# A change to a kernel

A Trainium2 kernel in raw Bass. Each change is traced through the code before it is run; then its result is given, and at the end why.

## The inputs

From the reference program:

~~~python
kernel_name = 'mk_macaron_d1_jaxref_r8_a8f6b9'
_drawn_inputs = setup_inputs
def setup_inputs(seed: int=0):
    np.random.seed(seed)
    _w = jnp.asarray
    def _L0_attn_setup():
        import jax, jax.numpy as jnp
        import numpy as np
        B, L = (2, 512)
        D_MODEL, D_INNER, D_STATE, D_CONV, DT_RANK = (128, 256, 16, 4, 64)
        EPS = 1e-05
        key = jax.random.key(seed)
        ks = jax.random.split(key, 8)
        s = lambda k, shape, scale=0.02: jax.random.normal(k, shape, jnp.float32) * scale
        A_init = jnp.tile(jnp.arange(1, D_STATE + 1, dtype=jnp.float32), (D_INNER, 1))
        return {'x': jax.random.normal(ks[0], (B, L, D_MODEL), jnp.float32), 'W_in': s(ks[1], (D_MODEL, 2 * D_INNER)), 'conv_w': s(ks[2], (D_INNER, D_CONV), 0.2), 'conv_b': jnp.zeros((D_INNER,), jnp.float32), 'W_x': s(ks[3], (D_INNER, DT_RANK + 2 * D_STATE)), 'W_dt': s(ks[4], (DT_RANK, D_INNER), 0.1), 'b_dt': jnp.full((D_INNER,), -4.6, jnp.float32), 'A_log': jnp.log(A_init), 'D_skip': jnp.ones((D_INNER,), jnp.float32), 'W_out': s(ks[5], (D_INNER, D_MODEL)), 'ln_g': jnp.ones((D_MODEL,), jnp.float32), 'ln_b': jnp.zeros((D_MODEL,), jnp.float32)}
    _L0_attn_in = _L0_attn_setup()
    def _L0_ffn_setup():
        import jax, jax.numpy as jnp
        import numpy as np
        B, S, DIM, FFN, E = (4, 256, 128, 512, 8)
        key = jax.random.key(seed)
        k0, k1, k2, k3 = jax.random.split(key, 4)
        scale = 0.02
        return {'hidden_states': jax.random.normal(k0, (B, S, DIM), jnp.float32), 'router_w': jax.random.normal(k1, (DIM, E), jnp.float32) * scale, 'router_b': jnp.zeros((E,), jnp.float32), 'w1': jax.random.normal(k2, (E, DIM, 2 * FFN), jnp.float32) * scale, 'w2': jax.random.normal(k3, (E, FFN, DIM), jnp.float32) * scale}
    _L0_ffn_in = _L0_ffn_setup()
    _d = {'L0_attn_x': _L0_attn_in['x'], 'L0_attn_W_in': _L0_attn_in['W_in'], 'L0_attn_conv_w': _L0_attn_in['conv_w'], 'L0_attn_conv_b': _L0_attn_in['conv_b'], 'L0_attn_W_x': _L0_attn_in['W_x'], 'L0_attn_W_dt': _L0_attn_in['W_dt'], 'L0_attn_b_dt': _L0_attn_in['b_dt'], 'L0_attn_A_log': _L0_attn_in['A_log'], 'L0_attn_D_skip': _L0_attn_in['D_skip'], 'L0_attn_W_out': _L0_attn_in['W_out'], 'L0_attn_ln_g': _L0_attn_in['ln_g'], 'L0_attn_ln_b': _L0_attn_in['ln_b'], 'L0_ffn_router_w': _L0_ffn_in['router_w'], 'L0_ffn_router_b': _L0_ffn_in['router_b'], 'L0_ffn_w1': _L0_ffn_in['w1'], 'L0_ffn_w2': _L0_ffn_in['w2']}
    _x0 = _d['L0_attn_x']
    _d['L0_attn_x'] = jax.random.normal(jax.random.fold_in(jax.random.key(seed), 1), (2, 1024, 128), dtype=_x0.dtype)
    del _x0
    return _d
def setup_inputs(seed=0):
    import zlib
    import numpy as np
    out = dict(_drawn_inputs(seed))
    spreads = {'L0_attn_conv_b': (0.0, 0.1),
     'L0_attn_b_dt': (-4.599999904632568, 0.6),
     'L0_attn_D_skip': (1.0, 0.2),
     'L0_attn_ln_g': (1.0, 0.2),
     'L0_attn_ln_b': (0.0, 0.1),
     'L0_ffn_router_b': (0.0, 0.8)}
    factors = {'L0_attn_W_x': 8.0,
     'L0_attn_W_dt': 8.0,
     'L0_attn_A_log': 8.0,
     'L0_ffn_router_w': 8.0,
     'L0_ffn_w1': 8.0,
     'L0_ffn_w2': 8.0}
    for name, (base, spread) in spreads.items():
        noise = np.random.default_rng([zlib.crc32(name.encode()), seed]).standard_normal(out[name].shape)
        drawn = base * np.exp(spread * noise) if base else spread * noise
        out[name] = jnp.asarray(drawn.astype(out[name].dtype))
    for name, factor in factors.items():
        out[name] = (out[name] * factor).astype(out[name].dtype)
    return out
~~~

## The kernel

This version passes the check below. Parts that the changes do not touch are left out, as marked.

~~~python
from contextlib import ExitStack
import concourse.bass as bass
from concourse import mybir
ALU = mybir.AluOpType
ACT = mybir.ActivationFunctionType
AX = mybir.AxisListType
F32 = mybir.dt.float32
BF16 = mybir.dt.bfloat16
I32 = mybir.dt.int32
U32 = mybir.dt.uint32
P = 128
EPS = 1e-5
GROUP = 4
def macaron_kernel(nc, x_in, W_in, conv_w, conv_b, W_x, W_dt, b_dt, A_log, D_skip, W_out, ln_g, ln_b,
                   router_w, router_b, w1, w2, out):
    B, L, D = x_in.shape
    N = B * L
    NT = N // P
    NG = NT // GROUP
# ... lines 20 to 24 left out
    S = A_log.shape[1]
# ... lines 26 to 28 left out
    CH = 512
    NC = N // CH
    CPB = L // CH
# ... lines 32 to 35 left out
    RW = D + 4
    PROB, RSTD, SHIFT = D, D + 1, D + 2
# ... lines 38 to 44 left out
    assert D == P and NH == 2 and E == 8 and 2 * S == 32 and SLOT_TILES % 2 == 1
    with ExitStack() as ctx:
# ... lines 47 to 52 left out
        x_rows = nc.dram_tensor("x_rows", (N, D), F32).ap()
# ... lines 54 to 72 left out
        w2_sb = sb("w2_sb", [P, E * FC * D])
# ... lines 74 to 79 left out
        W_out_sb = sb("W_out_sb", [P, NH, D])
# ... lines 81 to 86 left out
        ln_g_sb = sb("ln_g_sb", [P, D])
        ln_b_sb = sb("ln_b_sb", [P, D])
        x_tok = sb("x_tok", [P, NT, RW])
        xn_tok = sb("xn_tok", [P, NT * D])
# ... lines 91 to 95 left out
        std = sb("std", [P, NT])
        var_sb = sb("var_sb", [P, NT])
        eps_sb = sb("eps_sb", [P, 1])
        rstd_try = sb("rstd_try", [P, NT])
        rstd_fix = sb("rstd_fix", [P, NT])
# ... lines 101 to 103 left out
        rstd, shift = x_tok[:, :, RSTD], x_tok[:, :, SHIFT]
# ... lines 105 to 135 left out
        phase = sb("phase", [P, NH * B * (PAD + L) + 16 * CH])
# ... lines 137 to 150 left out
        xs_sb, xsn_sb, xsT_sb, w1_tile, gate_sb, u_sb, ys_sb, lanes, tiles1, tiles2 = carve(
            (P, XS_RING, RW), (P, NORM_RING, D), (P, TURN_RING, P), (P, W1_RING, 2 * F), (P, 2, F), (P, U_RING, F),
            (P, YS_RING, D),
# ... lines 154 to 157 left out
        xc_pre, _, soft_early = carve(
            (P, NH, B, PAD + L), (P, (8 + SCALED_RING) * CPB * CH - NH * B * (PAD + L)), (P, CPB, NH, CH))
# ... lines 160 to 175 left out
        loaded_x = [sem(f"loaded_x{g}") for g in range(NG)]
# ... lines 177 to 183 left out
        pool_step = sem("pool_step")
# ... lines 185 to 203 left out
        x_back = [sem(f"x_back{g}") for g in range(NG)]
        FF = [ffn_sems("ffn0", 0), ffn_sems("ffn1", 1)]
        FF[0].update({n: sem(f"ffn0_{n}") for n in ("router_psum", "router_ready")})
# ... lines 207 to 219 left out
        def x_row(j):
            return x_tok[:, j, 0:D]
        def norm_variance(dve, s, src, arrives, tiles):
            for j in range(tiles.start, tiles.stop):
                if arrives and j % GROUP == 0:
                    signal, count = arrives[j // GROUP]
# ... lines 226 to 228 left out
        def norm_spread(dve, s, last, tiles):
# ... lines 230 to 234 left out
            chain(dve, nc.vector.scalar_tensor_tensor(out=diff, in0=diff, scalar=D / 4.0, in1=diff, op0=ALU.mult,
# ... lines 236 to 241 left out
        def norm_rstd(dve, s, tiles, turn):
            fix, guess, variance = rstd_fix[:, tiles], rstd_try[:, tiles], var_sb[:, tiles]
            dve.wait_ge(s["var_ready"], turn)
            nc.vector.tensor_scalar(variance, spread[:, tiles], 1.0 / D, EPS, ALU.mult, ALU.add)
            dve.wait_ge(s["std_ready"], turn)
            chain(dve, nc.vector.reciprocal(guess, std[:, tiles]))
# ... lines 248 to 256 left out
        def normalise_vector(s, src, j):
            nc.vector.tensor_scalar(xn_tok[:, j * D:(j + 1) * D], src(j), x_tok[:, j, RSTD:RSTD + 1],
                                    x_tok[:, j, SHIFT:SHIFT + 1], ALU.mult, ALU.add).then_inc(s["xn_even"], 1)
        def normalise_scalar(s, src, j):
            nc.scalar.activation(xn_tok[:, j * D:(j + 1) * D], src(j), ACT.Identity, bias=x_tok[:, j, SHIFT:SHIFT + 1],
                                 scale=x_tok[:, j, RSTD:RSTD + 1]).then_inc(s["xn_odd"], 1)
        def deviation(act, s, tiles=ALL, turn=1):
            act.wait_ge(s["var_ready"], turn)
            nc.scalar.activation(std[:, tiles], spread[:, tiles], ACT.Sqrt, bias=eps_sb[:, 0:1], scale=1.0 / D
# ... lines 266 to 273 left out
        def pool_chain(pool, instruction):
            pool_count[0] += 1
            instruction.then_inc(pool_step, 1)
            pool.wait_ge(pool_step, pool_count[0])
        by_token = "(j p) d -> p j d"
        def wait_scattered(sp, f):
            for k in range(YS_RING):
                sp.wait_ge(f["ys_stored"][k], f["ys_before"][k] + 16 * ((SLOT_TILES - 1 - k) // YS_RING + 1))
        def store_rows(sp, f):
            sp.wait_ge(f["row_ready"], 1)
            for g in range(0, NG, 2):
                store_group(nc.sync, f, g)
        def store_group(engine, f, g):
            engine.dma_start(token_rows[g * CH:(g + 1) * CH, :].rearrange(by_token, p=P),
                             x_tok[:, g * GROUP:(g + 1) * GROUP, :]).then_inc(f["row_stored"], 16)
        def ys_bank(t):
            return psum[:, 6 - t % 2, 0:D]
        def xsT_bank(t):
            return psum[:, 7 - 3 * (t % 2), 0:P]
        def ffn_gpsimd(pool, f, into):
# ... lines 294 to 305 left out
            pool.wait_ge(f["row_stored"], 16 * NG)
# ... lines 307 to 313 left out
        def ffn_vector(dve, f, arrives):
# ... lines 315 to 338 left out
            nc.vector.tensor_scalar(x_tok[:, :, PROB], expo_sum[:], 0.5, None, ALU.mult).then_inc(f["row_ready"], 1)
# ... lines 340 to 365 left out
            for g in range(NG):
                pairs = slice(g * GROUP // 2, (g + 1) * GROUP // 2)
                nc.vector.tensor_tensor(at_lane[:, pairs], by_pairs(slot_parts[:, 1, g * GROUP:(g + 1) * GROUP], P),
                                        lane_number[:].unsqueeze(1).broadcast_to([P, GROUP // 2, P, 2]),
# ... lines 370 to 410 left out
            def give(t):
# ... lines 412 to 415 left out
                nc.vector.scalar_tensor_tensor(out=ys_sb[:, t % YS_RING, :], in0=ys_bank(t),
                                               scalar=xs_sb[:, t % XS_RING, PROB:PROB + 1],
                                               in1=xs_sb[:, t % XS_RING, 0:D], op0=ALU.mult, op1=ALU.add
# ... lines 419 to 434 left out
        def ffn_scalar(act, f, centred):
# ... lines 436 to 439 left out
            for g in range(NG):
                act.wait_ge(f["xT_psum"], g + 1)
                nc.scalar.copy(xnT[:, g * CH:(g + 1) * CH], psum[:, g, :]).then_inc(f["xT_ready"], 1)
# ... lines 443 to 450 left out
            for g in range(1, NG, 2):
                store_group(nc.scalar, f, g)
            def norm(t):
# ... lines 454 to 457 left out
                nc.scalar.activation(xsn_sb[:, t % NORM_RING, :], xs[:, 0:D], ACT.Identity, bias=xs[:, SHIFT:SHIFT + 1],
# ... lines 459 to 481 left out
        def ffn_tensor(pe, f, arrives):
# ... lines 483 to 487 left out
            def turn_x(g):
                if arrives:
                    pe.wait_ge(arrives[g], 16)
                else:
                    pe.wait_ge(M["x_ready"], GROUP * (g + 1))
                for k in range(GROUP):
                    last = nc.tensor.transpose(psum[:, g, k * P:(k + 1) * P], x_row(g * GROUP + k), ident[:])
                last.then_inc(f["xT_psum"], 1)
            def score(g):
                pe.wait_ge(f["xT_ready"], g + 1)
                if arrives and g == 0:
                    pe.wait_ge(f["router_ready"], 1)
                for j in range(g * GROUP, (g + 1) * GROUP):
                    nc.tensor.matmul(psum[:, 4, j * E:(j + 1) * E], xnT[:, j * P:(j + 1) * P], router_c[:],
                                     start=True, stop=True).then_inc(f["logits_psum"], 1)
            turn_x(0)
            turn_x(1)
            if arrives:
                keep_warm(3, 7)
                turn_x(2)
                score(0)
                keep_warm(2, 7)
                turn_x(3)
                score(1)
            else:
                score(0)
                score(1)
                keep_warm(6, 7)
                turn_x(2)
                turn_x(3)
            score(2)
            score(3)
            pe.wait_ge(f["chosen_ready"], 1)
            pe.wait_ge(consts_ready, 1)
            flat = chosen[:].rearrange("p e j -> p (e j)")
            nc.tensor.matmul(psum[:, 6, 0:E * NT], ones[:], flat, start=True, stop=True).then_inc(f["prefix_psum"], 1)
            nc.tensor.matmul(psum[:, 5, 0:E * NT], before_less[:], flat, start=True, stop=True).then_inc(f["prefix_psum"], 1)
            pe.wait_ge(f["at_tile_ready"], 1)
            for j in range(NT):
                pe.wait_ge(f["at_lane_ready"], j // GROUP + 1)
                i, k = divmod(j, 2)
                own_and_head = (at_lane[:, i, :, k], 7), (at_lane[:, i, 0:1, k].broadcast_to([P, P]), 6)
                for lanes_of, bank in own_and_head:
                    last = nc.tensor.matmul(psum[:, bank, 0:2 * SLOT_TILES], lanes_of,
                                            at_tile[:, :, i, :, k],
                                            start=(j == 0), stop=(j == NT - 1))
            last.then_inc(f["info_psum"], 1)
            keep_warm(9, 0)
            pe.wait_ge(f["token_row_ready"], 1)
            keep_warm(11, 0)
            pe.wait_ge(f["tile_expert_ready"], 1)
            def turn(t):
                pe.wait_ge(f["xsn_ready"], t + 1)
                if t >= 2:
                    pe.wait_ge(f["xsT_ready"], t - 1)
                nc.tensor.transpose(xsT_bank(t), xsn_sb[:, t % NORM_RING, :], ident[:]).then_inc(f["xsT_psum"], 1)
            def hidden(t, part):
                k = t % 2
                if part == 0:
                    pe.wait_ge(f["xsT_ready"], t + 1)
                    pe.wait_ge(f["w1_ready"], t + 1)
                if t >= 2:
                    pe.wait_ge(f["u_ready" if part else "gate_ready"], t - 1)
                for c in range(FC):
                    last = nc.tensor.matmul(psum[:, 2 * k + part, c * P:(c + 1) * P],
                                            w1_tile[:, t % W1_RING, part * F + c * P:part * F + (c + 1) * P],
                                            xsT_sb[:, t % TURN_RING, :], start=True, stop=True)
                last.then_inc(f["h_g" if part else "h_a"], 1)
            def down(t):
                e = nc.tensor.value_load(tile_expert[0:1, t:t + 1], min_val=0, max_val=E - 1)
                pe.wait_ge(f["u_ready"], t + 1)
                if t >= 2:
                    pe.wait_ge(f["ys_ready"], t - 1)
                for c in range(FC):
                    last = nc.tensor.matmul(ys_bank(t), u_sb[:, t % U_RING, c * P:(c + 1) * P],
                                            w2_sb[:, ds(e * (FC * D) + c * D, D)], start=(c == 0), stop=(c == FC - 1))
                last.then_inc(f["ys_psum"], 1)
            turn(0)
            for t in range(SLOT_TILES - 1):
                hidden(t, 0)
                if not t:
                    turn(1)
                hidden(t, 1)
                if t + 2 < SLOT_TILES:
                    turn(t + 2)
                if t >= LAG:
                    down(t - LAG)
            hidden(SLOT_TILES - 1, 0)
            down(SLOT_TILES - 3)
            hidden(SLOT_TILES - 1, 1)
            down(SLOT_TILES - 2)
            down(SLOT_TILES - 1)
        with nc.Block() as block:
            @block.sync
            def _(sp):
                sp.dma_start(router_sb[:], router_w).then_inc(loaded_small, 16)
                sp.dma_start(router_b_sb[:], router_b.partition_broadcast(P)).then_inc(loaded_small, 16)
                for g in range(NG):
                    sp.dma_start(x_tok[:, g * GROUP:(g + 1) * GROUP, 0:D],
                                 x_in.rearrange("b l d -> (b l) d")[g * CH:(g + 1) * CH, :].rearrange(by_token, p=P)
                                 ).then_inc(loaded_x[g], 16)
                for e in range(E):
                    if e == EARLY_EXPERTS:
                        store_rows(sp, FF[0])
                        sp.wait_ge(loaded_w[0], 32 * EARLY_EXPERTS)
                        sp.sem_inc(experts_landed, EARLY_EXPERTS)
                        sp.wait_ge(xs_loaded[2], 16)
                    half = loaded_w[e >= EARLY_EXPERTS]
                    sp.dma_start(w1_sb[:, e * 2 * F:(e + 1) * 2 * F], w1[e]).then_inc(half, 16)
                    sp.dma_start(w2_sb[:, e * FC * D:(e + 1) * FC * D].rearrange("p (c d) -> p c d", c=FC),
                                 w2[e].rearrange("(c p) d -> p c d", p=P)).then_inc(half, 16)
                sp.wait_ge(loaded_w[1], 32 * (E - EARLY_EXPERTS))
                sp.sem_inc(experts_landed, E - EARLY_EXPERTS)
                for dst, src in (
                        (W_in_sb[:], W_in), (W_dt_sb[0:R, :], W_dt), (W_dt_sb[BC:BC + 1, :], b_dt.unsqueeze(0)),
                        (W_out_sb[:], W_out.rearrange("(h p) d -> p h d", p=P)),
                        (W_x_sb[:], W_x.rearrange("(h p) r -> p h r", p=P)),
                        (conv_w_sb[:], conv_w.rearrange("(h p) k -> p h k", p=P)),
                        (A_sb[:], A_log.rearrange("(h p) s -> p h s", p=P)),
                        *((t[:, h:h + 1], v[h * P:(h + 1) * P].unsqueeze(1)) for h in range(NH)
                          for t, v in ((conv_b_sb, conv_b), (D_skip_sb, D_skip))),
                        (ln_g_sb[:], ln_g.partition_broadcast(P)), (ln_b_sb[:], ln_b.partition_broadcast(P))):
                    sp.dma_start(dst, src).then_inc(loaded_m, 16)
                sp.wait_ge(M["zeros_ready"], 1)
                for b in range(B):
                    for half in range(2):
                        states = slice(half * S // 2, (half + 1) * S // 2)
                        sp.dma_start(B_diag[b, states].rearrange("s j (p n) -> (s j p) n", p=P).rearrange(
                            "(p r) n -> p (r n)", p=P), dt[:, 0, :]).then_inc(M["diag_clear"], 16)
                wait_scattered(sp, FF[0])
                for g in range(NG):
                    sp.dma_start(x_tok[:, g * GROUP:(g + 1) * GROUP, 0:D],
                                 x_rows[g * CH:(g + 1) * CH, :].rearrange(by_token, p=P)
                                 ).then_inc(x_back[g], 16)
            @block.gpsimd
            def _(pool):
                pool_chain(pool, nc.gpsimd.memset(ident[:], 0.0))
                nc.gpsimd.affine_select(out=ident[:], in_=ident[:], compare_op=ALU.not_equal, fill=1.0, base=0,
                                        pattern=[[-1, P]], channel_multiplier=1).then_inc(ident_ready, 1)
                pool.wait_ge(ident_ready, 1)
                nc.gpsimd.tensor_scalar(centre[:], ident[:], -1.0 / D, None, ALU.add).then_inc(centre_ready, 1)
                nc.gpsimd.memset(x_tok[:, :, SHIFT + 1:RW], 0.0)
                nc.gpsimd.memset(eps_sb[:], EPS)
                pool_chain(pool, nc.gpsimd.memset(ones[:], 1.0))
                pool_chain(pool, nc.gpsimd.affine_select(out=earlier[:], in_=ones[:], compare_op=ALU.is_ge,
                                                         fill=0.0, base=-1, pattern=[[1, P]],
                                                         channel_multiplier=-1))
                pool_chain(pool, nc.gpsimd.tensor_tensor(before_less[:], earlier[:], ones[:], ALU.subtract))
                nc.gpsimd.iota(expert_iota_i[:], [[0, NT], [1, E]], base=0, channel_multiplier=0)
                nc.gpsimd.iota(tile_base_i[:], [[P, SLOT_TILES]], base=0, channel_multiplier=0)
                lane_number_i = dt[:, 1, 0:2 * P].bitcast(I32).rearrange("p (m k) -> p m k", k=2)
                tile_number_i = dt[:, 0, 0:2 * SLOT_TILES].bitcast(I32).rearrange("p (t k) -> p t k", k=2)
                nc.gpsimd.iota(lane_number_i, [[1, P], [0, 2]], base=0, channel_multiplier=0)
                nc.gpsimd.iota(tile_number_i, [[1, SLOT_TILES], [0, 2]], base=0, channel_multiplier=0)
                nc.gpsimd.iota(token_tile_i[:], [[P, NT]], base=0, channel_multiplier=0)
                pool_chain(pool, nc.gpsimd.iota(partition_i[:], [[0, 1]], base=0, channel_multiplier=1))
                nc.gpsimd.tensor_copy(lane_number[:], lane_number_i)
                nc.gpsimd.tensor_copy(tile_number[:], tile_number_i)
                nc.gpsimd.tensor_copy(tile_base[:], tile_base_i[:])
                nc.gpsimd.tensor_copy(token_tile[:], token_tile_i[:])
                nc.gpsimd.tensor_copy(partition[:], partition_i[:])
                pool_chain(pool, nc.gpsimd.tensor_copy(expert_eighth[:], expert_iota_i[:]))
                nc.gpsimd.tensor_scalar(expert_eighth[:], expert_eighth[:], 1.0 / E, None, ALU.mult)
                nc.gpsimd.memset(minus_big[:], -BIG)
                pool_chain(pool, nc.gpsimd.memset(scan_keep[:], 1.0))
                nc.gpsimd.memset(scan_keep[:, :, 0:1], 0.0).then_inc(consts_ready, 1)
                nc.gpsimd.memset(dt[:, 0, :], 0.0).then_inc(M["zeros_ready"], 1)
                ffn_gpsimd(pool, FF[0], x_rows)
            @block.vector
            def _(dve):
                landed = [(loaded_x[g], 16) for g in range(NG)]
                norm_statistics(dve, FF[0], x_row, landed)
                ffn_vector(dve, FF[0], landed)
            @block.scalar
            def _(act):
                ffn_scalar(act, FF[0], True)
            @block.tensor
            def _(pe):
                pe.wait_ge(ident_ready, 1)
                keep_warm(8, 4)
                ffn_tensor(pe, FF[0], loaded_x)
        chunk = [slice(c * CH, (c + 1) * CH) for c in range(NC)]
        batch = [slice(b * L, (b + 1) * L) for b in range(B)]
        def two_banks(at):
            return psum[:, at:at + 2, :].rearrange("p k t -> p (k t)")
        SLOTS = 2
        dBx_bank = [two_banks(2 * (1 - slot)) for slot in range(SLOTS)]
        Y_AT = 2 * SLOTS
        y_bank = [two_banks(Y_AT + 2 * q) for q in range(CPB)]
        yzT = xc
        yzT_bank = [dBx_bank[0], dBx_bank[0], y_bank[0], y_bank[1]]
        O_PARTS = [(0, GROUP), (GROUP, GROUP), (2 * GROUP, GROUP), (3 * GROUP, 2), (NT - 2, 2)]
        def o_rows(j, count=1):
            bank = Y_AT + 1 if j >= NT - 2 else j // GROUP
            return psum[:, bank, j % GROUP * D:(j % GROUP + count) * D]
        SKIP_BEHIND = range(8, 8 + 2 * TB, 2)
        LAST = 2
        UNITS = [(b, s, h) for b in range(B) for s in range(S) for h in range(NH)]
        PAIRS = [(b, s) for b in range(B) for s in range(S)]
        K = len(UNITS)
        KB = K // B
        def centre_W_out(dve):
            chain(dve, nc.vector.tensor_reduce(W_mean[:], W_out_sb[:], AX.X, ALU.add))
            chain(dve, nc.vector.tensor_scalar(W_mean[:], W_mean[:], 1.0 / D, None, ALU.mult))
            nc.vector.tensor_tensor(W_out_sb[:], W_out_sb[:], W_mean[:].unsqueeze(2).broadcast_to([P, NH, D]),
                                    ALU.subtract).then_inc(M["W_centred"], 1)
        EARLY_STATES = 3
        def diagonal(b, states, t):
            first = B_diag[b, states.start, t, 0:1]
            return bass.AP(first.tensor, first.offset, [[P + 1, P], [2 * P * P, states.stop - states.start], [1, 1]])
        def recurrence_sync(sp):
            def store_C(b):
                for c in range(b * CPB, (b + 1) * CPB):
                    sp.wait_ge(M["bc_ready"], c + 1)
                    sp.dma_start(c_rows[:, chunk[c]], proj_sb[R + S:BC, c, :]).then_inc(M["c_stored"][b], 16)
            def store_diagonals(b, states):
                sp.wait_ge(M["B_cols_ready"], b + 1)
                for t in range(DIAG_TILES):
                    sp.dma_start(diagonal(b, states, t), B_cols[:, b * TB + ACT_TILES + t, states],
                                 allow_slow_non_contiguous=True).then_inc(M["diag_stored"][b], 16)
            def load_diagonals(j):
                b, s = PAIRS[j]
                stores = 1 if b or s < EARLY_STATES else 2
                sp.wait_ge(M["diag_stored"][b], 16 * DIAG_TILES * stores)
                if j == 2:
                    sp.wait_ge(M["dtxT_psum"], CPB)
# ... lines 714 to 736 left out
        def recurrence_gpsimd(pool):
# ... lines 738 to 746 left out
            for b in range(B):
                rows = x_tok[:, batch_tiles[b], 0:D]
                nc.gpsimd.tensor_tensor(rows, rows, ln_b_sb[:].unsqueeze(1).broadcast_to([P, TB, D]),
# ... lines 750 to 768 left out
        def hold_turned(c, turned):
            nc.scalar.wait_ge(M["dtxT_psum"], c + 1)
            nc.scalar.copy(dtxT[:, c * GROUP:(c + 1) * GROUP, :].rearrange("p j m -> p (j m)"), turned
# ... lines 772 to 777 left out
        def turn_B(b, turned):
            nc.tensor.wait_ge(M["bc_ready"], CPB * (b + 1))
            for j in range(TB):
                c, q = divmod(b * TB + j, GROUP)
# ... lines 782 to 784 left out
        def turn_dtx(c, turned):
            nc.tensor.wait_ge(M["dtx_ready"], c + 1)
            for j in range(GROUP):
# ... lines 788 to 791 left out
        def recurrence_vector(dve):
            def gate(g):
                b, q = divmod(g, CPB)
                dve.wait_ge(M["summed"], KB * (b + 1))
                rows = silu_z[:, g * GROUP:(g + 1) * GROUP, :].rearrange("p j m -> p (j m)")
                nc.vector.tensor_tensor(rows, y_bank[q], rows, ALU.mult).then_inc(M["yz_ready"], 1)
            for k in range(K):
# ... lines 799 to 808 left out
                if k == 1:
                    dve.wait_ge(M["dtxT_psum"], CPB + 1)
                    nc.vector.tensor_copy(dtxT[:, CPB * GROUP:(CPB + 1) * GROUP, :].rearrange("p j m -> p (j m)"),
# ... lines 812 to 820 left out
            def scale_part(part):
                first, count = O_PARTS[part]
                dve.wait_ge(M["o_squared"], first + count)
                rows = xn_tok[:, first * D:(first + count) * D].rearrange("p (j d) -> p j d", d=D)
                nc.vector.tensor_tensor(rows, o_rows(first, count).rearrange("p (j d) -> p j d", d=D),
                                        ln_g_sb[:].unsqueeze(1).broadcast_to([P, count, D]), ALU.mult
                                        ).then_inc(M["o_scaled"], 1)
            def rstd_of_o(b):
                tiles = batch_tiles[b]
                fix, guess, variance = rstd_fix[:, tiles], rstd_try[:, tiles], var_sb[:, tiles]
                nc.vector.tensor_scalar(variance, o_sum[:, tiles], 1.0 / D, EPS, ALU.mult, ALU.add)
                dve.wait_ge(M["o_std_ready"], b + 1)
                chain(dve, nc.vector.reciprocal(guess, std[:, tiles]))
# ... lines 834 to 838 left out
            def add_rows(b):
                dve.wait_ge(M["x_plus_b"], b + 1)
                dve.wait_ge(M["o_scaled"], 2 if b == 0 else len(O_PARTS))
                for j in range(b * TB, (b + 1) * TB):
                    nc.vector.scalar_tensor_tensor(out=x_row(j), in0=xn_tok[:, j * D:(j + 1) * D],
# ... lines 844 to 854 left out
            row_stats(range(0, GROUP))
            scale_part(2)
            row_stats(range(GROUP, TB))
# ... lines 858 to 861 left out
            norm_spread(dve, FF[1], row_stats(range(TB, NT)), ALL)
            norm_rstd(dve, FF[1], ALL, 1)
            ffn_vector(dve, FF[1], None)
        def recurrence_scalar(act):
# ... lines 866 to 885 left out
            def hold_yzT(g):
                act.wait_ge(M["yzT_psum"], g + 1)
                nc.scalar.copy(yzT[:, :, chunk[g]].rearrange("p h (j t) -> p j h t", t=P),
                               yzT_bank[g].rearrange("p (j h t) -> p j h t", j=GROUP, h=NH)
                               ).then_inc(M["yzT_ready"], 1)
            def squares(part):
                first, count = O_PARTS[part]
                act.wait_ge(M["o_psum"], part + 1)
                for j in range(first, first + count):
                    nc.scalar.activation(dt[:, 0, j * D:(j + 1) * D], o_rows(j), ACT.Square,
                                         accum_out=o_sum[:, j:j + 1]).then_inc(M["o_squared"], 1)
            def o_deviation(b):
                act.wait_ge(M["o_squared"], TB * (b + 1))
                nc.scalar.activation(std[:, batch_tiles[b]], o_sum[:, batch_tiles[b]], ACT.Sqrt, bias=eps_sb[:, 0:1],
                                     scale=1.0 / D).then_inc(M["o_std_ready"], 1)
# ... lines 901 to 929 left out
            ffn_scalar(act, FF[1], False)
        def recurrence_tensor(pe):
# ... lines 932 to 956 left out
                    pe.wait_ge(M["yz_ready"], b * CPB)
                if k >= K - LAST:
                    pe.wait_ge(M["hC_last"], k - K + LAST + 1)
                else:
                    pe.wait_ge(M["hC_ready"], k + 1)
                for t in range(TB):
                    mm = nc.tensor.matmul(y_at(t, h), hC[:, k % HC_RING, t * P:(t + 1) * P], ident[:], is_transpose=True,
                                          start=not s and not h and t % 2 == 0, stop=k % KB == KB - 1 and t % 2 == 1)
                mm.then_inc(M["summed"], 1)
            def skip(b, t):
                for h in range(NH):
                    nc.tensor.matmul(y_at(t, h), xc[:, h, b * L + t * P:b * L + (t + 1) * P], D_diag[:, h, :],
                                     start=False, stop=False)
            def turn_yz(g):
                pe.wait_ge(M["yz_ready"], g + 1)
                if g < CPB:
                    pe.wait_ge(M["scan_done"], K - SLOTS + 1)
                if g == 1:
                    pe.wait_ge(M["yzT_ready"], 1)
                for j in range(GROUP):
                    for h in range(NH):
                        at = (j * NH + h) * P
                        last = nc.tensor.transpose(yzT_bank[g][:, at:at + P], silu_z[:, g * GROUP + j, h * P:(h + 1) * P],
                                                   ident[:])
                last.then_inc(M["yzT_psum"], 1)
            def project(c):
                pe.wait_ge(M["yzT_ready"], c + 1)
                if not c:
                    pe.wait_ge(M["W_centred"], 1)
                    pe.wait_ge(M["scan_done"], K)
                for j in range(c * GROUP, (c + 1) * GROUP):
                    for h in range(NH):
                        mm = nc.tensor.matmul(o_rows(j), yzT[:, h, j * P:(j + 1) * P], W_out_sb[:, h, :],
                                              start=(h == 0), stop=(h == NH - 1))
                    if any(j + 1 == first + count for first, count in O_PARTS):
                        mm.then_inc(M["o_psum"], 1)
            pe.wait_ge(M["dt_ready"], 1)
            keep_warm(4, 2)
            turn_dtx(0, turned_bank[0])
            pe.wait_ge(M["dt_ready"], 2)
            keep_warm(4, 4)
            turn_dtx(1, turned_bank[1])
            pe.wait_ge(M["dtxT_ready"], 1)
            turn_B(1, B_bank[1])
            keep_warm(12, 3)
            pe.wait_ge(M["B_cols_ready"], B)
            inject(0)
            pe.wait_ge(M["dt_ready"], 4)
            inject(1)
            turn_dtx(2, turned_bank[2])
            for k in range(K):
                if k + SLOTS < K and k != KB + 2:
                    inject(k + SLOTS)
                if k == KB + 1:
                    inject(k + 1 + SLOTS)
                if k == 0:
                    pe.wait_ge(M["dtxT_ready"], 2)
                    turn_dtx(3, turned_bank[3])
                if k == 1:
                    pe.wait_ge(M["dtxT_ready"], NC - 1)
                    pe.wait_ge(M["dtxT_dve"], 1)
                if k == K - LAST - 1:
                    turn_yz(0)
                if k == K - LAST:
                    turn_yz(1)
                if k >= 1:
                    add(k - 1)
                    if (k - 1) % KB in SKIP_BEHIND:
                        skip((k - 1) // KB, SKIP_BEHIND.index((k - 1) % KB))
            add(K - 1)
            project(0)
            project(1)
            turn_yz(2)
            turn_yz(3)
            project(2)
            project(3)
            ffn_tensor(pe, FF[1], None)
        v_banks = [psum[:, 2 * ((c + 1) % NC):2 * ((c + 1) % NC) + NH, :] for c in range(NC)]
        B_bank = [psum[:, 1, :], psum[:, 2, :]]
        turned_bank = [v_banks[c].rearrange("p h t -> p (h t)") for c in (0, 1, 2, 1)]
        XN_VECTOR, XN_SCALAR = (0, 2, 3, 5, 7), (1, 4, 6)
        HALF = NT // B
        batch_tiles = [slice(b * HALF, (b + 1) * HALF) for b in range(B)]
        with nc.Block() as block:
            @block.sync
            def _(sp):
                recurrence_sync(sp)
                store_rows(sp, FF[1])
                wait_scattered(sp, FF[1])
            @block.gpsimd
            def _(pool):
                nc.gpsimd.memset(W_dt_sb[R:BC, :], 0.0).then_inc(M["pads_clear"], 1)
                pool.wait_ge(M["pads_clear"], 1)
                nc.gpsimd.memset(xc_pre[:, :, :, 0:PAD], 0.0).then_inc(M["pads_clear"], 1)
                pool.wait_ge(M["pads_clear"], 2)
                pool.wait_ge(M["z_psum"], NC)
                nc.gpsimd.memset(proj_sb[BC:BC + 1, :, :], 1.0).then_inc(M["pads_clear"], 1)
                pool.wait_ge(M["pads_clear"], 3)
                for c in range(CPB, NC):
                    pool.wait_ge(M["dt_ready"], c + 1)
                    times_x(nc.gpsimd, c)
                recurrence_gpsimd(pool)
                ffn_gpsimd(pool, FF[1], out.rearrange("b l d -> (b l) d"))
            @block.vector
            def _(dve):
                dve.wait_ge(loaded_m, 16 * M_LOADS)
                centre_W_out(dve)
                landed = [(x_back[g], 16) for g in range(NG)]
                norm_variance(dve, M["norm"], x_row, landed, batch_tiles[0])
                norm_rstd(dve, M["norm"], batch_tiles[0], 1)
                norm_shift(M["norm"], batch_tiles[0])
                dve.wait_ge(M["norm"]["shift_ready"], 1)
                for j in XN_VECTOR:
                    normalise_vector(M["norm"], x_row, j)
                norm_variance(dve, M["norm"], x_row, landed, batch_tiles[1])
                norm_rstd(dve, M["norm"], batch_tiles[1], 2)
                norm_shift(M["norm"], batch_tiles[1])
                dve.wait_ge(M["pads_clear"], 2)
                for c in range(NC):
                    b, q = divmod(c, CPB)
                    for tap in range(TAPS):
                        for h in range(NH):
                            shifted = xc_pre[:, h, b, q * CH + tap:q * CH + tap + CH]
                            w = conv_w_sb[:, h, tap:tap + 1]
                            if tap == 0:
                                dve.wait_ge(M["xc_pre_ready"], NH * c + h + 1)
                                step = nc.vector.tensor_scalar(xc[:, h, chunk[c]], shifted, w, conv_b_sb[:, h:h + 1],
                                                               ALU.mult, ALU.add)
                            else:
                                dve.wait_ge(M["conv_step"], NH * (TAPS * c + tap - 1) + h + 1)
                                step = nc.vector.scalar_tensor_tensor(
                                    out=xc[:, h, chunk[c]], in0=shifted, scalar=w, in1=xc[:, h, chunk[c]],
                                    op0=ALU.mult, op1=ALU.add)
                            step.then_inc(M["conv_step"], 1)
                def error(c):
                    dve.wait_ge(M["round_ready"], c + 1)
                    nc.vector.tensor_tensor(log_err[:, c], soft(c), log_err[:, c], ALU.subtract
                                            ).then_inc(M["dve_err_ready"], 1)
                def error_below(c):
                    dve.wait_ge(M["lifted"], c - CPB + 1)
                    nc.vector.scalar_tensor_tensor(out=log_err[:, c], in0=log_err[:, c], scalar=-1.0, in1=soft(c),
                                                   op0=ALU.add, op1=ALU.subtract).then_inc(M["dve_err_ready"], 1)
                def give_back(c):
                    dve.wait_ge(M["soft_ln_ready"], c + 1)
                    dve.wait_ge(M["dve_err_ready"], c + 1)
                    nc.vector.tensor_tensor(dt[:, :, chunk[c]], dt[:, :, chunk[c]], log_err[:, c],
                                            ALU.add if c < CPB else ALU.subtract).then_inc(M["dve_log_ready"], 1)
                def delta(c):
                    dve.wait_ge(M["dve_log_ready"], c + 1)
                    nc.vector.scalar_tensor_tensor(out=dt[:, :, chunk[c]], in0=v_banks[c], scalar=0.0,
                                                   in1=dt[:, :, chunk[c]], op0=ALU.max, op1=ALU.add
                                                   ).then_inc(M["dt_ready"], 1)
                for h in range(NH):
                    nc.vector.tensor_scalar(D_diag[:, h, :], ident[:], D_skip_sb[:, h:h + 1], None, ALU.mult)
                dve.wait_ge(M["A_exp"], 1)
                nc.vector.tensor_scalar(neg_A[:], A_sb[:].rearrange("p h s -> p (h s)"), -1.0, None, ALU.mult
                                        ).then_inc(M["neg_A_ready"], 1)
                rounded(0)
                error(0)
                rounded(1)
                error(1)
                for c in range(CPB):
                    give_back(c)
                    delta(c)
                    dve.wait_ge(M["dt_ready"], c + 1)
                    times_x(nc.vector, c)
                for c in range(CPB, NC):
                    error_below(c)
                for c in range(CPB, NC):
# ... lines 1126 to 1129 left out
            @block.scalar
            def _(act):
                act.wait_ge(loaded_m, 16 * M_LOADS)
                def evacuate(g):
                    act.wait_ge(M["norm"]["xnT_psum"], g + 1)
                    nc.scalar.copy(xnT[:, g * CH:(g + 1) * CH], psum[:, NG + g, :]).then_inc(M["norm"]["xnT_ready"], 1)
                def hold(c, halves=1):
                    b, q = divmod(c, CPB)
                    each = NH // halves
                    for h in range(0, NH, each):
                        act.wait_ge(M["xc_psum"], NH * c + h + each)
                        nc.scalar.copy(xc_pre[:, h:h + each, b, PAD + q * CH:PAD + (q + 1) * CH],
                                       psum[:, 2 * (c % 2) + h:2 * (c % 2) + h + each, :]
                                       ).then_inc(M["xc_pre_ready"], each)
                def silu_gate(c):
                    act.wait_ge(M["z_psum"], c + 1)
                    nc.scalar.activation(silu_z[:, c * GROUP:(c + 1) * GROUP, :].rearrange("p j m -> p (j m)"),
                                         two_banks(NG + 2 * (c % 2)),
# ... lines 1148 to 1206 left out
            @block.tensor
            def _(pe):
                pe.wait_ge(loaded_m, 16 * M_LOADS)
                keep_warm(16, 0)
                def turn_xn(g):
                    pe.wait_ge(M["norm"]["xn_even"], sum(j < (g + 1) * GROUP for j in XN_VECTOR))
                    pe.wait_ge(M["norm"]["xn_odd"], sum(j < (g + 1) * GROUP for j in (*XN_SCALAR, *range(HALF, NT))))
                    for k in range(GROUP):
                        j = g * GROUP + k
                        last = nc.tensor.transpose(psum[:, NG + g, k * P:(k + 1) * P], xn_tok[:, j * D:(j + 1) * D],
# ... lines 1217 to 1225 left out
                def gates(c):
# ... lines 1227 to 1229 left out
                    for j in range(GROUP):
                        tile = c * GROUP + j
                        mm = nc.tensor.matmul(psum[:, NG + 2 * (c % 2) + j // 2, j % 2 * DI:(j % 2 + 1) * DI],
# ... lines 1233 to 1299 left out
~~~

## The check

Each version is built for the chip and then run in the instruction-level simulator with its race detector on. The run must end, and the outputs must be finite and agree with the reference within bounds. A version can fail by a data race, a semaphore race, a deadlock, NaN or inf, wrong values, a read of memory that it has not written, or a refusal by the build. The simulator fills memory that was never written with NaN and refuses most reads of bytes that still belong to an earlier tile.

## Change 1, to the kernel above

~~~diff
--- before.py
+++ after.py
@@ -628,6 +628,9 @@
                 nc.gpsimd.tensor_scalar(centre[:], ident[:], -1.0 / D, None, ALU.add).then_inc(centre_ready, 1)
                 nc.gpsimd.memset(x_tok[:, :, SHIFT + 1:RW], 0.0)
                 nc.gpsimd.memset(eps_sb[:], EPS)
+                pool_chain(pool, nc.gpsimd.memset(var_sb[:], 0.5))
+                pool_chain(pool, nc.gpsimd.memset(std[:], -0.5))
+                pool_chain(pool, nc.gpsimd.tensor_tensor(rstd_fix[:], var_sb[:], std[:], ALU.pow))
                 pool_chain(pool, nc.gpsimd.memset(ones[:], 1.0))
                 pool_chain(pool, nc.gpsimd.affine_select(out=earlier[:], in_=ones[:], compare_op=ALU.is_ge,
                                                          fill=0.0, base=-1, pattern=[[1, P]],
~~~

### Trace

1. The single hunk sits in the first block's `@block.gpsimd`, between `memset(eps_sb[:], EPS)` and the memset of `ones`.
 - Line one: Pool writes 0.5 to all of `var_sb`, [128, 16], and increments `pool_step`.
 - Line two: Pool writes -0.5 to all of `std`, [128, 16], and increments `pool_step`.
 - Line three: Pool reads both, raises one to the other with `ALU.pow`, writes `rstd_fix`, and increments `pool_step`.
 No PSUM bank, allocation or new semaphore is touched.

2. Does the `pool_step` count survive three more links? `pool_count[0] += 1`, `instruction.then_inc(pool_step, 1)`, `pool.wait_ge(pool_step, pool_count[0])`. The memset of `ident` takes value 1, the new lines take 2, 3 and 4, and `ones` takes 5 where it took 2. Both sides come from one counter, so later links shift together. Each link waits for its own increment, and the printed code has no other engine waiting on `pool_step`. The count closes.

3. Are the operands legal? All three tensors come from `sb(...)`, have shape `[P, NT]`, and are read and written over the whole tile. GpSimd may touch SBUF, and no PSUM is involved. The numbers are finite: 0.5 to the power -0.5 is about 1.414. The Trainium skill does not say whether GpSimd accepts `pow` in a two-tensor instruction. This stays an open risk of a refusal, with no line that shows one.

4. Are the inputs of the `pow` ready on Pool? Consecutive Pool instructions are not a barrier between the Q7 cores, but each partition here stays on its own core, and both memsets are waited for (`pool_step` 2 and 3). The read is ordered after the writes within Pool. The neighbour before is the memset of `eps_sb`, the neighbour after is `ones`; neither overlaps these three tiles.

5. Who else uses `std` in this block? `deviation` writes it on ScalarE: `act.wait_ge(s["var_ready"], turn)` then `activation(std[:, tiles], ..., bias=eps_sb[:, 0:1]`. The bias is itself written by Pool just before the new lines, so some wait must cover that memset. The memset carries no increment of its own; `ident_ready` and `centre_ready` both come before it. The printed signal after it that leaves Pool is `consts_ready`, which now also follows the `pow`. Where ScalarE waits for it is in left-out lines (436 to 439 or 443 to 450). If that wait is `consts_ready`, `std` is ordered.

6. Who else uses `rstd_fix`? `norm_rstd` names it `fix`; the printed part reaches `dve.wait_ge(s["std_ready"], turn)` and the reciprocal into `guess` before any visible place for a write to `fix`. With step 5's wait, that write follows ScalarE's `std`, hence follows Pool. This one is conditional on step 5 but plausible.

7. Who else uses `var_sb`? In `norm_rstd`: `dve.wait_ge(s["var_ready"], turn)`, then at once `nc.vector.tensor_scalar(variance, spread[:, tiles], 1.0 / D, EPS, ALU.mult, ALU.add)`. This write comes before `dve.wait_ge(s["std_ready"], turn)`, so ScalarE's wait does not protect it. `var_ready` gates the statistics that VectorE computes from `x_row`.

8. Does anything earlier on VectorE wait for Pool? The block begins with `landed = [(loaded_x[g], 16) ...]` and `norm_statistics(dve, FF[0], x_row, landed)`. The waits handed in are 16 on `loaded_x[0]` to `loaded_x[3]`, incremented by DMAs from the sync queue. Those DMAs do not wait on Pool. The visible part of `norm_spread` is a `chain` on VectorE over `diff`, with no Pool-made constant. The bodies at lines 226 to 241 are partly left out, so a hidden wait cannot be excluded, but this arithmetic needs none: D and EPS are immediates.

9. Real order: Pool writes `var_sb` at `pool_step` 2 and reads it until 4. VectorE writes column 0 to 15 of it after the four loads and the statistics. Time normally puts Pool first, but no printed semaphore links the two. The engines synchronise only through semaphores, so VectorE's write is unordered both with Pool's memset and with the `pow` read. Before the change Pool never touched `var_sb`, so no old wait was needed there.

10. Could values go wrong instead? With Pool first, all three tiles are rewritten before use, so outputs stay the same. No deadlock arises, since Pool's additions wait only on Pool.

11. The forecast ranks first the unordered `var_sb` accesses between Pool and VectorE, which the race detector should report. Behind it stands a refusal of `pow` on GpSimd. A pass would need a Pool wait hidden in the left-out statistics lines. The expected result is a data race.

Verdict before the run: it fails with a data race (chance of passing: 17 in 100).

### Result

The version failed with a data race.

~~~text
RaceCondition: Single-core race (core 0)
WRITE(var_sb) without proper synchronization with prior op READ(var_sb) which is Pool instruction #13, but this WRITE is only synchronized with Pool instructions through #4.
Prior Instruction I-123 :  PL TensorTensor wait:S[pool_step]>=3 out=[dt.float32@rstd_fix_set:[[16, 128], [1, 16]]] in=[dt.float32@var_sb_set:[[16, 128], [1, 16]], dt.float32@std_set:[[16, 128], [1, 16]]] op=AluOpType.pow  update:S[pool_step]++1
Current Instruction I-359 : DVE TensorScalarPtr wait:S[ffn0_var_ready]>=1 out=[dt.float32@var_sb_set:[[16, 128], [1, 16]]] in=[dt.float32@spread_set:[[16, 128], [1, 16]], 0.0078125, 0.00001] op0=AluOpType.mult reverse0=False op1=AluOpType.add reverse1=False apply_transpose=False is_tensor_scalar_addr=False is_scalar_tensor_tensor=False is_tensor_tensor_scan=False negate_second_output=False 
~~~

## Trying a fix

Steps 7 and 9 found this fault: I-359 is the `tensor_scalar` into `variance`, I-123 the `pow`, Pool #13, while VectorE is ordered only through Pool #4. The repair must order VectorE after the `pow`, whose own increment makes `pool_step` 4.

~~~diff
--- before.py
+++ after.py
@@ -660,4 +660,5 @@
             def _(dve):
                 landed = [(loaded_x[g], 16) for g in range(NG)]
+                dve.wait_ge(pool_step, 4)
                 norm_statistics(dve, FF[0], x_row, landed)
                 ffn_vector(dve, FF[0], landed)
~~~

VectorE's writes to `var_sb` and `rstd_fix` now follow the `pow`. ScalarE's write to `std` likely follows too, through `var_ready`, whose increment is in left-out lines. Pool's first four links wait only on Pool, so no deadlock cycle is added. The fifth increment comes after Pool's own wait for 4, so it cannot race with the new wait. The remaining risk is a hidden use of one of the three tiles, which seems small. Chance of passing: 94 in 100.

The patched version passed the check.

The run confirms that the new wait orders the three tiles as the check requires; the patched version was not run on a chip. It cures the fault and keeps all of the change. Placed before `norm_statistics`, the wait also holds the statistics, earlier than `var_sb` itself needs, which gives up any overlap of theirs with Pool's first four links. That ScalarE's `std` follows through `var_ready` rests on left-out lines.

## Why change 1 failed

The deciding rule is that engines have separate instruction streams and synchronise only through semaphores, which the Trainium skill's page "Trainium Architecture — The Big Picture" states. Before the change no printed Pool line touched `var_sb`, so VectorE's write needed no wait for Pool.

On a chip, a `var_sb` memset landing after VectorE's write could corrupt the variance; the reported read alone spoils only the `pow` result.

The trace in hindsight. The forecast was right. Steps 7 and 9 decided it.

Step 5 is false in "The printed signal after it that leaves Pool is `consts_ready`": `M["zeros_ready"]` is also incremented later on Pool, and sync waits for it.

Step 2's count holds, and the patched version builds on it by waiting for 4. The doubt in step 3 is settled for this check, since the `pow` was built and ran. Steps 5 and 6 rested on left-out lines, as did the doubt in step 8, which the message closes.

To carry over. When a new instruction on another engine touches an existing scratch tile, find every access to that tile on the other engines, before and after it, where either of the two writes, and check that a chain of semaphore waits orders the pair, one way or the other; a wait that stands after an access on its engine does not hold that access back.
